# A change to a kernel

A Trainium2 kernel in raw Bass for eight cores. Each change is traced through the code before it is run; then its result is given, and at the end why.

## The reference

~~~python
import numpy as np
import jax
import jax.numpy as jnp
def _softmax(x, axis=-1):
    return jax.nn.softmax(x, axis=axis)
def _gelu(x):
    return jax.nn.gelu(x, approximate=True)
def _silu(x):
    return jax.nn.silu(x)
def _sigmoid(x):
    return jax.nn.sigmoid(x)
def _layernorm(x, axis=-1, eps=1e-05):
    m = jnp.mean(x, axis=axis, keepdims=True)
    v = jnp.var(x, axis=axis, keepdims=True)
    return (x - m) / jnp.sqrt(v + eps)
def _scatter_add(tgt, idx, src, axis=0):
    return tgt.at[idx].add(src)
def _segment_sum(src, seg, n):
    return jax.ops.segment_sum(src, seg, n)
kernel_name = 'mk_adaln_d1_jaxref_r4_1bcd97'
def setup_inputs(seed: int=0):
    np.random.seed(seed)
    _w = jnp.asarray
    def _L0_attn_setup():
        import jax, jax.numpy as jnp
        import numpy as np
        B, T, K, H = (2, 512, 256, 16)
        key = jax.random.key(seed)
        ks = jax.random.split(key, 9)
        sc = 0.02
        return {'x': jax.random.normal(ks[0], (B, T, K), dtype=jnp.float32), 'Wq_w': jax.random.normal(ks[1], (K, K), dtype=jnp.float32) * sc, 'Wq_b': jax.random.normal(ks[2], (K,), dtype=jnp.float32) * sc, 'Wk_w': jax.random.normal(ks[3], (K, K), dtype=jnp.float32) * sc, 'Wk_b': jax.random.normal(ks[4], (K,), dtype=jnp.float32) * sc, 'Wv_w': jax.random.normal(ks[5], (K, K), dtype=jnp.float32) * sc, 'Wv_b': jax.random.normal(ks[6], (K,), dtype=jnp.float32) * sc, 'Wo_w': jax.random.normal(ks[7], (K, K), dtype=jnp.float32) * sc, 'Wo_b': jax.random.normal(ks[8], (K,), dtype=jnp.float32) * sc}
    _L0_attn_in = _L0_attn_setup()
    def _L0_ffn_setup():
        import jax, jax.numpy as jnp
        import numpy as np
        E = 8
        K = 2
        D = 256
        B, N = (4, 1024)
        DC = 128
        key = jax.random.key(seed)
        ks = jax.random.split(key, 6)
        x = jax.random.normal(ks[0], (B, N, D), jnp.float32)
        cond = jax.random.normal(ks[1], (B, N, DC), jnp.float32)
        mask = jnp.ones((B, N), jnp.float32)
        W_shared = jax.random.normal(ks[2], (D, D), jnp.float32) * 0.02
        W_expert = jax.random.normal(ks[3], (D, D), jnp.float32) * 0.02
        W_gate = jax.random.normal(ks[4], (D, E - 1), jnp.float32) * 0.02
        bias = jnp.zeros((D,), jnp.float32)
        return dict(x=x, cond=cond, mask=mask, W_shared=W_shared, W_expert=W_expert, W_gate=W_gate, bias=bias)
    _L0_ffn_in = _L0_ffn_setup()
    _L0_c = _w((lambda *s: np.random.randn(*s).astype(np.float32) * 0.05)(4, 256))
    _L0_wmod = _w((lambda *s: np.random.randn(*s).astype(np.float32) * 0.05)(256, 6 * 256) * 256 ** (-0.5))
    _d = {'L0_attn_x': _L0_attn_in['x'], 'L0_attn_Wq_w': _L0_attn_in['Wq_w'], 'L0_attn_Wq_b': _L0_attn_in['Wq_b'], 'L0_attn_Wk_w': _L0_attn_in['Wk_w'], 'L0_attn_Wk_b': _L0_attn_in['Wk_b'], 'L0_attn_Wv_w': _L0_attn_in['Wv_w'], 'L0_attn_Wv_b': _L0_attn_in['Wv_b'], 'L0_attn_Wo_w': _L0_attn_in['Wo_w'], 'L0_attn_Wo_b': _L0_attn_in['Wo_b'], 'L0_ffn_cond': _L0_ffn_in['cond'], 'L0_ffn_mask': _L0_ffn_in['mask'], 'L0_ffn_W_shared': _L0_ffn_in['W_shared'], 'L0_ffn_W_expert': _L0_ffn_in['W_expert'], 'L0_ffn_W_gate': _L0_ffn_in['W_gate'], 'L0_ffn_bias': _L0_ffn_in['bias'], 'L0_c': _L0_c, 'L0_wmod': _L0_wmod}
    _x0 = _d['L0_attn_x']
    _d['L0_attn_x'] = jax.random.normal(jax.random.fold_in(jax.random.key(seed), 1), (4, 1024, 256), dtype=_x0.dtype)
    del _x0
    return _d
def reference(L0_attn_x, L0_attn_Wq_w, L0_attn_Wq_b, L0_attn_Wk_w, L0_attn_Wk_b, L0_attn_Wv_w, L0_attn_Wv_b, L0_attn_Wo_w, L0_attn_Wo_b, L0_ffn_cond, L0_ffn_mask, L0_ffn_W_shared, L0_ffn_W_expert, L0_ffn_W_gate, L0_ffn_bias, L0_c, L0_wmod):
    def _L0_attn_ref(x, Wq_w, Wq_b, Wk_w, Wk_b, Wv_w, Wv_b, Wo_w, Wo_b):
        import jax, jax.numpy as jnp
        import numpy as np
        B, T, K, H = (2, 512, 256, 16)
        b, t, k = x.shape
        h = H
        s = k // h
        q = x @ Wq_w.T + Wq_b
        kk = x @ Wk_w.T + Wk_b
        v = x @ Wv_w.T + Wv_b
        q = q.reshape(b, t, h, s).transpose(0, 2, 1, 3)
        kk = kk.reshape(b, t, h, s).transpose(0, 2, 1, 3)
        v = v.reshape(b, t, h, s).transpose(0, 2, 1, 3)
        dot = jnp.einsum('bhqd,bhkd->bhqk', q, kk)
        causal = jnp.tril(jnp.ones((t, t), dtype=bool))
        dot = jnp.where(causal, dot, -jnp.inf)
        dot = dot / jnp.sqrt(jnp.asarray(k, dot.dtype))
        attn = jax.nn.softmax(dot, axis=-1)
        out = jnp.einsum('bhqk,bhkd->bhqd', attn, v)
        out = out.transpose(0, 2, 1, 3).reshape(b, t, k)
        return out @ Wo_w.T + Wo_b
    def _L0_ffn_ref(x, cond, mask, W_shared, W_expert, W_gate, bias):
        import jax, jax.numpy as jnp
        import numpy as np
        E = 8
        K = 2
        D = 256
        B, N = (4, 1024)
        DC = 128
        b, n, d = x.shape
        T = b * n
        xf = x.reshape(T, d)
        scores = jax.nn.softmax(xf @ W_gate, axis=-1)
        expert_weights, _ = jax.lax.top_k(scores, K)
        expert_weights = expert_weights / expert_weights.sum(-1, keepdims=True)
        expert_indices = (jnp.arange(T * K) % E).reshape(T, K)
        te = expert_indices.reshape(-1)
        w = expert_weights.reshape(-1)
        capacity = K * T // E
        order = jnp.argsort(te, stable=True)
        sorted_e = te[order]
        hist = jnp.bincount(te, length=E)
        starts = jnp.concatenate([jnp.zeros((1,), hist.dtype), jnp.cumsum(hist)[:-1]])
        pos = jnp.arange(T * K) - starts[sorted_e]
        valid = pos < capacity
        dest = jnp.where(valid, sorted_e * capacity + pos, E * capacity)
        tok = order // K
        gathered = jnp.zeros((E * capacity + 1, d), x.dtype).at[dest].set(xf[tok])
        gathered = gathered[:-1]
        y = gathered @ W_expert.T
        contrib = w[order][:, None] * y[jnp.minimum(dest, E * capacity - 1)]
        moe_out = jnp.zeros((T, d), x.dtype).at[tok].add(jnp.where(valid[:, None], contrib, 0.0))
        shared = xf @ W_shared.T
        out = (shared + moe_out + bias).reshape(b, n, d)
        return out
    x = L0_attn_x
    mod = (_silu(L0_c) @ L0_wmod).reshape(L0_c.shape[0], 6, 1, -1)
    sa, ca, ga, sb, cb, gb = (mod[:, 0], mod[:, 1], mod[:, 2], mod[:, 3], mod[:, 4], mod[:, 5])
    ga = (2 * (ga >= 0) - 1) * jnp.maximum(jnp.abs(ga), 0.25)
    gb = (2 * (gb >= 0) - 1) * jnp.maximum(jnp.abs(gb), 0.25)
    h = _layernorm(x, axis=-1) * (1 + ca) + sa
    x = x + ga * _L0_attn_ref(h, L0_attn_Wq_w, L0_attn_Wq_b, L0_attn_Wk_w, L0_attn_Wk_b, L0_attn_Wv_w, L0_attn_Wv_b, L0_attn_Wo_w, L0_attn_Wo_b)
    h = _layernorm(x, axis=-1) * (1 + cb) + sb
    x = x + gb * _L0_ffn_ref(h, L0_ffn_cond, L0_ffn_mask, L0_ffn_W_shared, L0_ffn_W_expert, L0_ffn_W_gate, L0_ffn_bias)
    return x
_drawn_inputs = setup_inputs
def setup_inputs(seed=0):
    import zlib
    import numpy as np
    out = dict(_drawn_inputs(seed))
    spreads = {'L0_ffn_bias': (0.0, 0.31)}
    factors = {'L0_attn_Wq_w': 8.0,
     'L0_attn_Wq_b': 8.0,
     'L0_attn_Wk_w': 8.0,
     'L0_attn_Wk_b': 8.0,
     'L0_attn_Wv_w': 8.0,
     'L0_attn_Wv_b': 8.0,
     'L0_attn_Wo_w': 8.0,
     'L0_attn_Wo_b': 8.0,
     'L0_ffn_W_gate': 8.0}
    for name, (base, spread) in spreads.items():
        noise = np.random.default_rng([zlib.crc32(name.encode()), seed]).standard_normal(out[name].shape)
        drawn = base * np.exp(spread * noise) if base else spread * noise
        out[name] = jnp.asarray(drawn.astype(out[name].dtype))
    for name, factor in factors.items():
        out[name] = (out[name] * factor).astype(out[name].dtype)
    return out
~~~

## The kernel

This version passes the check below. Parts that the changes do not touch are left out, as marked.

~~~python
from contextlib import ExitStack
import concourse.bass as bass
from concourse import mybir
from concourse.alu_op_type import AluOpType as ALU
ACT = mybir.ActivationFunctionType
AX = mybir.AxisListType
F32 = mybir.dt.float32
BF16 = mybir.dt.bfloat16
P = 128
CORES = 8
B, T, D = 4, 1024, 256
SHARE = CORES // B
OWN = T // SHARE
H, DH = 16, 16
KT = D // P
NJ = T // P
XN = 2
OT = P // SHARE
NI = OWN // P
NC = 2
CJ, CI = NJ // NC, NI // NC
CK, CQ = T // NC, OWN // NC
BANK = 512
HG = 4
NG = H // HG
GROUPS = NC * NG
HT = H // KT
E_GATE = 7
# ... lines 29 to 31 left out
MASKED = -1.0e38
NPARTS = 3
Q_PARTS = (1, 2, 0, 0, 0, 1)
# ... lines 35 to 41 stand in the diff
TAIL = ALL_ROWS - ROWS
MOD_SA, MOD_CA, MOD_GA, MOD_SB, MOD_CB, MOD_GB = range(6)
def key_blocks():
    tiles = [[] for _ in range(NC)]
    for i in range(NI):
        seen = (i + 1) * 2 * P
        for piece, key0 in enumerate(range(0, seen, BANK)):
            keys = min(BANK, seen - key0)
            heads = BANK // keys
            tiles[i // CI] += [(i, piece, h, heads, key0, keys) for h in range(0, HG, heads)]
    return tiles
MAX_TILES = key_blocks()
PIECES = 1 + max(x[1] for c in MAX_TILES for x in c)
UNITS = [(c, t, j, max(0, OT * j - CQ * c), CQ - max(0, OT * j - CQ * c), j >= CJ * c)
         for c in range(NC) for t in range(NG) for j in range(CJ * (c + 1))]
NU = len(UNITS)
FIRST_UNIT = {g: next(u for u, x in enumerate(UNITS) if NG * x[0] + x[1] == g) for g in range(GROUPS)}
LAST_UNIT = {g: max(u for u, x in enumerate(UNITS) if NG * x[0] + x[1] == g) for g in range(GROUPS)}
# ... lines 60 to 62 left out
QK_ORDER = (("k", 0), ("q", 0), ("k", 1), ("q", 1))
def group(c, t):
    return NG * c + t
# ... lines 66 to 72 stand in the diff
    v 0 1, modc 1, h 1 0, h 1 1, part 0 3 2, store 0 3 1, score 0 0 0, score 0 1 0, score 0 0 1, qk 1 0, v 1 0,
    store 0 3 2, late, store 1 0 0, store 1 0 1, qk 1 1, score 0 0 2, score 0 0 3, score 0 1 1,
    score 0 0 4, store 1 0 2, store 1 1 0, score 0 0 5, score 0 1 2, split 0 0 0, store 1 1 1, part 1 0 1, qk 1 3,
    part 1 0 2, part 1 1 1, bvo, qk 1 2, store 1 1 2, m 0 0, split 0 0 1, store 1 3 0, split 0 0 2, part 1 1 2,
    split 0 0 3, split 0 0 4, part 1 2 1, score 0 1 3, score 0 1 4, score 0 1 5, v 1 1, split 0 1 0,
    split 0 1 1,
attend 0, split 0 1 2, split 0 1 3, split 0 1 4, score 0 2 0, score 0 2 1, store 1 2 0, store 1 2 1,
attend 1, store 1 2 2, score 0 2 2, score 0 2 3,
attend 2, score 0 2 4, part 1 2 2,
# ... lines 82 to 135 left out
PLAN = [tuple(int(x) if x.isdigit() else x for x in step.split()) for step in ORDER.replace("\n", " ").split(",")]
# ... lines 137 to 157 left out
    return ("part", *arg, 1) if what == "qk" and arg[0] == 0 else tile
# ... lines 159 to 161 left out
def banks():
    first, last = PLAN.index(("attend", 0)), PLAN.index(("weigh", NU - 1))
    bank, before, held, in_scores, turn = {}, {}, {}, {}, {"first": 0, "beside": 0, "last": 0}
# ... lines 165 to 169 left out
        bank[x], before[x] = n, held.get(n)
# ... lines 171 to 175 left out
def adaln_block(nc, x, xo, c_t, wmod, wq_t, wk_t, wv_t, wo_t, wse_t, wgate, bqkv_t, rows, drop_key, out):
    with ExitStack() as ctx:
        def sb(name, shape, dt=F32):
            return ctx.enter_context(nc.sbuf_tensor(name, shape, dt))
        def pb(name, shape, dt=F32):
            return ctx.enter_context(nc.psum_tensor(name, shape, dt))
        def sem(name):
            return ctx.enter_context(nc.semaphore(name))
# ... lines 184 to 199 left out
        silu = sb("silu", [P, KT])
        silu_b = sb("silu_b", [P, KT, P])
        modc = sb("modc", [P, 2, 2, KT])
        gate_bc = sb("gate_bc", [P, 2, D])
        gsign = sb("gsign", [P, 2, D])
        gabs = sb("gabs", [P, 2, D])
# ... lines 206 to 212 stand in the diff
        xs = sb("xs", [P, NJ, D])
        xn = sb("xn", [P, NJ, D])
        ht = sb("ht", [P, KT, T])
        stats = [sb("ln0_st", [P, NJ, 6]), sb("ln1_st", [P, NI, 6])]
        mv = [sb("ln0_mv_", [P, NJ, 2]), sb("ln1_mv_", [P, NI, 2])]
        ve = [sb("ln0_ve", [P, NJ]), sb("ln1_ve", [P, NI])]
        rstd = [sb("ln0_rs", [P, NJ]), sb("ln1_rs", [P, NI])]
        stage = [sb(f"stage{n}", [P, CK if n % 2 == 0 else CQ]) for n in range(4)]
        rest = [sb(f"rest{n}", [P, CK if n % 2 == 0 else CQ]) for n in range(4)]
        parts = [[sb(f"parts{c}_{n}", [P, NPARTS, CK if n % 2 == 0 else CQ], BF16) for n in range(4)] for c in range(NC)]
        v = sb("v", [P, NJ, H, DH + 1])
        qs = sb("qs", [ALL_ROWS, NC, H, CQ], BF16)
        ks = sb("ks", [ALL_ROWS, H, T], BF16)
# ... lines 226 to 232 stand in the diff
        on = sb("on", [P, NI, H, DH])
        ont = sb("ont", [P, NI, KT, P])
        x1 = sb("x1", [P, NI, D])
        xn2 = sb("xn2", [P, NI, D])
        ht2 = sb("ht2", [P, KT, OWN])
# ... lines 238 to 256 left out
        x_loaded = [sem(f"x_loaded{n}") for n in range(NJ // XN)]
        c_loaded = sem("c_loaded")
        wm_loaded = [sem(f"wm_loaded{n}") for n in range(2)]
        wk_loaded = sem("wk_loaded")
        wq_loaded = sem("wq_loaded")
        wv_loaded = sem("wv_loaded")
        k_cleared = sem("k_cleared")
# ... lines 264 to 270 stand in the diff
        slot_dropped = sem("slot_dropped")
        bv_spread = sem("bv_spread")
        drop_loaded = sem("drop_loaded")
# ... lines 274 to 281 left out
        tile_act = sem("tile_act")
# ... lines 283 to 287 left out
        part_ready = [[sem(f"part{p}_ready{c}") for p in range(NPARTS)] for c in range(NC)]
# ... lines 289 to 307 left out
        def bank_of(tile):
            return work[BANK_OF[tile]]
        block = ctx.enter_context(nc.Block())
        @block.sync
        def _(sp):
            def store(c, n, part):
                which, mt = QK_ORDER[n]
                heads = slice(mt * HT, (mt + 1) * HT)
# ... lines 316 to 358 left out
        def _(pool):
            def consts():
# ... lines 361 to 365 left out
                for m in (ident, ident_b):
                    pool.affine_select(out=m[:, :], in_=m[:, :], compare_op=ALU.not_equal, fill=1.0, base=0,
                                       pattern=[[-1, P]], channel_multiplier=1).then_inc(pool_const, 1)
                pool.affine_select(out=mask_b[:, :], in_=mask_b[:, :], compare_op=ALU.is_ge, fill=MASKED, base=1,
                                   pattern=[[-1, 2 * P]], channel_multiplier=2).then_inc(pool_const, 1)
                pool.memset(v[:, :, :, DH:DH + 1], 1.0).then_inc(pool_const, 1)
            def rstd_of(s, c):
                n = 1 if s else CJ
                rows_of = slice(n * c, n * c + n)
# ... lines 375 to 392 left out
            def gates():
                taken(pool, ("gbc",))
                pool.tensor_scalar(gsign[:, :, :], gate_bc[:, :, :], 0.0, 2.0, ALU.is_ge, ALU.mult).then_inc(gate_step, 1)
                pool.wait_ge(gate_step, 1)
                pool.tensor_scalar(gsign[:, :, :], gsign[:, :, :], 1.0, None, ALU.subtract).then_inc(gate_step, 1)
# ... lines 398 to 403 left out
            def scale(n):
# ... lines 405 to 411 left out
                elif n == 1:
                    for k in range(KT):
                        pool.tensor_tensor(wse_g[:, k, :, :], wse[:, k, :, :],
                                           gate_bc[:, 1:2, :].to_broadcast([P, 2, D]), ALU.mult).then_inc(scaled, 1)
                else:
                    pool.wait_ge(scaled, 1)
                    for c in range(NC):
                        to = x1[:, CI * c:CI * c + CI, :]
                        pool.tensor_tensor(to, to, gbias[:, 0:1, :].to_broadcast([P, CI, D]),
                                           ALU.add).then_inc(wo_biased, 1)
            def add_bias(i):
                pool.wait_ge(xn_ready[1][i], 1)
                pool.tensor_tensor(x1[:, i, :], x1[:, i, :], gbias[:, 1, :], ALU.add).then_inc(ffn_biased, 1)
            def mask_unit(u):
                pool.wait_ge(exp_done, u + 1)
# ... lines 427 to 432 stand in the diff
                pool.affine_select(out=rows_of, in_=rows_of, compare_op=ALU.not_equal, fill=MASKED,
                                   base=K_ROW - 1, pattern=[[1, T // (SHARE * QB)], [0, SHARE * QB]],
                                   channel_multiplier=-1).then_inc(k_banded, 1)
                pool.wait_ge(q_cleared, 1)
                pool.affine_select(out=q_tail[:, :], in_=q_tail[:, :], compare_op=ALU.is_ge, fill=0.0,
                                   base=QB - QB * K_ROW - 1, pattern=[[-1, OWN]], channel_multiplier=QB
                                   ).then_inc(q_banded, 1)
# ... lines 440 to 445 stand in the diff
                elif what == "part" and arg[0] == 1:
                    (rest_of if arg[2] == 1 else third_part)(arg[1])
                elif what == "gbc":
                    gates()
                elif what == "scale":
                    scale(*arg)
                elif what == "norm" and arg[0] == 1 and arg[1] < LAST_I:
                    i = arg[1]
                    pool.wait_ge(ln_rstd[1][i], 2)
                    pool.tensor_scalar(xn2[:, i, :], x1[:, i, :], mv[1][:, i, 0:1], rstd[1][:, i:i + 1],
                                       ALU.subtract, ALU.mult).then_inc(xn_ready[1][i], 1)
# ... lines 457 to 461 left out
        def _(act):
            def modulate(c, k):
# ... lines 464 to 467 left out
                act.activation(ht[:, k, c * CK:(c + 1) * CK], bank_of(("h", c, k)), ACT.Identity,
                               bias=modc[:, 0, 0, k:k + 1], scale=modc[:, 0, 1, k:k + 1]).then_inc(tile_act, 1)
            def modulate2(i, k):
# ... lines 471 to 474 left out
                act.activation(ht2[:, k, i * P:(i + 1) * P], bank_of(("h2", i, k))[:, 0:P], ACT.Identity,
                               bias=modc[:, 1, 0, k:k + 1], scale=modc[:, 1, 1, k:k + 1]).then_inc(tile_act, 1)
            def first_part(c, n):
                which, mt = QK_ORDER[n]
                bias = bqk[:, 0 if which == "q" else 1, mt:mt + 1]
# ... lines 480 to 482 left out
                act.activation(parts[c][n][:, 0, :], bank, ACT.Identity, bias=bias).then_inc(part_ready[c][0], 1)
                if c == 1:
                    act.activation(stage[n][:, :], bank, ACT.Identity, bias=bias).then_inc(tile_act, 1)
            def second_part(n):
                act.wait_ge(rest_ready, n + 1)
                act.activation(parts[1][n][:, 1, :], rest[n][:, :], ACT.Copy).then_inc(part_ready[1][1], 1)
            def values(c, n):
# ... lines 490 to 493 left out
                act.activation(v[:, j:j + 2, :, 0:DH], bank_of(("v", c, n)).rearrange("p (j h d) -> p j h d", j=2, d=DH),
                               ACT.Copy).then_inc(tile_act, 1)
            def exps(u):
                c, t, j, first, width, masked = UNITS[u]
                if u >= NP_BUF:
                    act.wait_ge(pv_done, u - NP_BUF + 1)
                act.wait_ge(st_mm, u + 1)
                act.activation(probs[u % NP_BUF][:, :, 0:width], ps_t[u % 2][:, :, 0:width], ACT.Exp,
# ... lines 502 to 519 stand in the diff
                               q_tail[M_ROW:ALL_ROWS, c * CQ:(c + 1) * CQ].rearrange("p (o n) -> p o n", o=1)
                               .to_broadcast([TAIL, H, CQ]), ACT.Copy).then_inc(q_tailed[c], 1)
# ... lines 522 to 528 stand in the diff
                elif what == "h" and taker((what, *arg)) == "act":
                    modulate(*arg)
                elif what == "h2" and taker((what, *arg)) == "act":
                    modulate2(*arg)
                elif what == "qk":
                    first_part(*arg)
                elif what == "part" and arg[0] == 1 and arg[2] == 1:
# ... lines 536 to 538 left out
                elif what == "gbc":
                    tile_wait(act, ("gbc",))
                    act.activation(gate_bc[:, :, :].rearrange("p e d -> p (e d)"), bank_of(("gbc",)),
                                   ACT.Copy).then_inc(tile_act, 1)
# ... lines 543 to 550 left out
                elif what == "on" and taker((what, *arg)) == "act":
                    i, k = arg
                    tile_wait(act, ("on", i, k))
                    act.activation(ont[:, i, k, :], bank_of(("on", i, k))[:, 0:P], ACT.Copy).then_inc(tile_act, 1)
                elif what == "gsoft":
                    i, = arg
                    act.wait_ge(g_step[i], 1)
                    act.activation(lexp[:, i, 0:E_GATE], bank_of(("gate", i))[:, 0:E_GATE], ACT.Exp, bias=lmin[:, i:i + 1],
                                   accum_out=lsum[:, i:i + 1]).then_inc(tile_act, 1)
        @block.vector
        def _(dve):
            def statistics(s, src, i, c):
                dve.bn_stats(stats[s][:, i, :], src).then_inc(ln_stats[s][c], 1)
            def rows_of(i):
# ... lines 565 to 584 left out
            def modulation(half):
                tile_wait(dve, ("modc", half))
                bank = bank_of(("modc", half))
                dve.tensor_copy(modc[:, half, 0, :], bank[:, 0:KT]).then_inc(mod_step, 1)
                dve.tensor_scalar(modc[:, half, 1, :], bank[:, KT:2 * KT], 1.0, None, ALU.add).then_inc(tile_dve, 1)
            def modulate2(i, k):
# ... lines 591 to 593 left out
                dve.tensor_scalar(ht2[:, k, i * P:(i + 1) * P], bank_of(("h2", i, k))[:, 0:P], modc[:, 1, 1, k:k + 1],
                                  modc[:, 1, 0, k:k + 1], ALU.mult, ALU.add).then_inc(tile_dve, 1)
            def modulate(c, k):
# ... lines 597 to 599 left out
                dve.tensor_scalar(ht[:, k, c * CK:(c + 1) * CK], bank_of(("h", c, k)), modc[:, 0, 1, k:k + 1],
                                  modc[:, 0, 0, k:k + 1], ALU.mult, ALU.add).then_inc(tile_dve, 1)
            def parts_of(n, part):
                which, mt = QK_ORDER[n]
                to = parts[0][n]
                if part == 1:
                    bias = bqk[:, 0 if which == "q" else 1, mt:mt + 1]
                    wide = CK if which == "k" else CQ
                    dve.wait_ge(part_ready[0][0], n + 1)
                    dve.scalar_tensor_tensor(out=rest[n][:, :], in0=bank_of(("qk", 0, n))[:, 0:wide], scalar=bias,
                                             in1=to[:, 0, :], op0=ALU.add, op1=ALU.subtract).then_inc(tile_dve, 1)
                    taken(dve, ("qk", 0, n))
                    dve.tensor_copy(to[:, 1, :], rest[n][:, :]).then_inc(part_ready[0][1], 1)
                else:
                    dve.wait_ge(part_ready[0][1], n + 1)
                    dve.tensor_tensor(to[:, 2, :], rest[n][:, :], to[:, 1, :],
                                      ALU.subtract).then_inc(part_ready[0][2], 1)
            def maximum(c, t, k):
                i, piece, h0, heads, key0, keys = MAX_TILES[c][k]
                tile_wait(dve, ("score", c, t, k))
                dve.tensor_reduce(mpart[:, t % 2, h0:h0 + heads, i - CI * c, piece],
                                  bank_of(("score", c, t, k))[:, 0:heads * keys].rearrange("p (h n) -> p h n", h=heads),
# ... lines 622 to 644 stand in the diff
                bank = bank_of(("turn", c, t))[:, 0:CI * P].rearrange("p (i h r) -> p i h r", i=CI, h=HG)
                g = group(c, t)
                dve.reciprocal(rec[:, g, :, :], bank[:, :, :, DH]).then_inc(rec_ready, 1)
                dve.wait_ge(rec_ready, g + 1)
                dve.tensor_tensor(on[:, CI * c:CI * c + CI, HG * t:HG * t + HG, :], bank[:, :, :, 0:DH],
                                  rec[:, g, :, :].rearrange("p i (h o) -> p i h o", o=1).to_broadcast([P, CI, HG, DH]),
                                  ALU.mult).then_inc(tile_dve, 1)
            def output(i, k):
# ... lines 653 to 657 left out
                dve.tensor_tensor(x1[:, i, :], bank_of(("wo", i, k))[:, 0:D], x1[:, i, :], ALU.add).then_inc(tile_dve, 1)
            def gate_top(*blocks):
# ... lines 660 to 669 left out
                for i in blocks:
                    dve.wait_ge(g_step[i], 4)
                    dve.tensor_tensor(tsum[:, i:i + 1], top8[:, i, 0:1], top8[:, i, 1:2], ALU.add).then_inc(g_step[i], 1)
# ... lines 673 to 679 left out
                for i in blocks:
                    dve.wait_ge(g_step[i], 7)
                    dve.tensor_tensor(wsum[:, i:i + 1], wtop[:, i, 0:1], wtop[:, i, 1:2], ALU.add).then_inc(g_step[i], 1)
            def base(i):
# ... lines 684 to 688 left out
                dve.tensor_tensor(y[:, i, :], bank_of(("ffn", i, 0))[:, 0:D], x1[:, i, :], ALU.add).then_inc(tile_dve, 1)
            def finish(i):
                taken(dve, ("ffn", i, 0))
                tile_wait(dve, ("ffn", i, 1))
                dve.wait_ge(g_step[i], 8)
                dve.scalar_tensor_tensor(out=res[:, i, :], in0=bank_of(("ffn", i, 1))[:, 0:D], scalar=wsum[:, i:i + 1],
                                         in1=y[:, i, :], op0=ALU.mult, op1=ALU.add).then_inc(tile_dve, 1)
            def consts():
                dve.memset(k_tail[:, :], 0.0).then_inc(k_cleared, 1)
                dve.memset(q_tail[:, :], 1.0).then_inc(q_cleared, 1)
                dve.memset(mpart[:, :, :, :, :], MASKED).then_inc(dve_const, 1)
                dve.memset(score[:, :, E_GATE:], -1.0).then_inc(dve_const, 1)
# ... lines 701 to 718 stand in the diff
                                q_tail[M_ROW:ALL_ROWS, c * CQ:(c + 1) * CQ].rearrange("p (o n) -> p o n", o=1)
                                .to_broadcast([TAIL, H, CQ])).then_inc(q_tailed[c], 1)
            def silu_of_c():
                dve.wait_ge(silu_step, 1)
                dve.tensor_scalar(ect[:, :], ect[:, :], 1.0, None, ALU.add).then_inc(silu_step, 1)
                dve.wait_ge(silu_step, 2)
                dve.reciprocal(ect[:, :], ect[:, :]).then_inc(silu_step, 1)
                dve.wait_ge(silu_step, 3)
                dve.tensor_tensor(silu[:, :], ct[:, :], ect[:, :], ALU.mult).then_inc(silu_step, 1)
            consts()
# ... lines 729 to 739 stand in the diff
                elif what == "stats":
                    first_norm(*arg)
                elif what == "stats2":
# ... lines 743 to 756 left out
                elif what == "spread":
                    dve.wait_ge(silu_step, 4)
                    dve.tensor_copy(silu_b[:, :, :], silu[:, :].rearrange("p (k o) -> p k o", o=1)
                                    .to_broadcast([P, KT, P])).then_inc(silu_step, 1)
                    dve.wait_ge(wk_loaded, 32)
                    dve.tensor_copy(bv_b[:, :, :], bqkv[:, 2, :].rearrange("p (k o) -> p k o", o=1)
                                    .to_broadcast([P, KT, P])).then_inc(bv_spread, 1)
                elif what == "bvo":
                    tile_wait(dve, ("bvo",))
                    dve.tensor_tensor(bob_bc[:, 0, :], bob_bc[:, 0, :], bank_of(("bvo",))[:, 0:D],
                                      ALU.add).then_inc(tile_dve, 1)
# ... lines 768 to 797 left out
        def _(pe):
# ... lines 799 to 802 left out
            def modulation(half):
# ... lines 804 to 808 left out
                for m in ((MOD_SB, MOD_CB) if half else (MOD_SA, MOD_CA)):
                    for f in range(KT):
                        for k in range(KT):
                            mm = pe.matmul(bank[:, n:n + 1], wm[:, k, m, f * P:(f + 1) * P], silu[:, k:k + 1],
# ... lines 813 to 815 left out
            def spread_gates():
# ... lines 817 to 819 left out
                for e, m in enumerate((MOD_GA, MOD_GB)):
                    for k in range(KT):
                        mm = pe.matmul(bank[:, e * D:(e + 1) * D], silu_b[:, k, :], wm[:, k, m, :],
                                       start=(k == 0), stop=(k == KT - 1))
                mm.then_inc(tile_mm, 1)
            def value_bias():
# ... lines 826 to 828 left out
                for k in range(KT):
                    mm = pe.matmul(bank[:, 0:D], bv_b[:, k, :], wo[:, k, :], start=(k == 0), stop=(k == KT - 1))
                mm.then_inc(tile_mm, 1)
            def transpose_h(c, k):
                bank = claim(("h", c, k))
                for q in range(CJ):
                    pe.wait_ge(xn_ready[0][c], q + 1)
                    mm = pe.transpose(bank[:, q * P:(q + 1) * P], xn[:, CJ * c + q, k * P:(k + 1) * P], ident[:, :])
                mm.then_inc(tile_mm, 1)
            def project_qk(c, n):
# ... lines 839 to 841 left out
                for k in range(KT):
                    taken(pe, ("h", c, k))
                    keys = ht[:, k, c * CK:(c + 1) * CK]
                    if which == "k":
                        mm = pe.matmul(bank, wk[:, k, mt * P:(mt + 1) * P], keys, start=(k == 0), stop=(k == KT - 1))
                    else:
                        mm = pe.matmul(bank[:, 0:CQ], wq[:, k, mt * P:(mt + 1) * P],
                                       keys.rearrange("p (n s) -> p n s", s=SHARE)[:, :, 0],
                                       start=(k == 0), stop=(k == KT - 1))
                mm.then_inc(tile_mm, 1)
            def values(c, n):
# ... lines 853 to 855 left out
                for i in range(2):
                    j = CJ * c + 2 * n + i
                    for k in range(KT):
                        mm = pe.matmul(bank[:, i * D:(i + 1) * D], ht[:, k, j * P:(j + 1) * P], wv[:, k, :],
                                       start=(k == 0), stop=(k == KT - 1))
                mm.then_inc(tile_mm, 1)
            def scores(c, t, k):
                i, piece, h0, heads, key0, keys = MAX_TILES[c][k]
                if k == 0:
# ... lines 865 to 867 left out
                    if t == 0:
                        pe.wait_ge(q_tailed[c], 1)
                        pe.wait_ge(slot_dropped, 1)
# ... lines 871 to 873 left out
                for h in range(heads):
                    mm = pe.matmul(bank[:, h * keys:(h + 1) * keys], qs[:, c, HG * t + h0 + h, q0:q0 + P],
                                   ks[:, HG * t + h0 + h, key0:key0 + keys],
                                   start=(h == 0), stop=(h == heads - 1 and not diagonal))
                if diagonal:
                    to = bank[:, 0:heads * keys].rearrange("p (h n) -> p h n", h=heads)[:, :, keys - 2 * P:keys]
                    mm = pe.matmul(to, ident_b[:, :], mask_b[:, :].rearrange("p (o n) -> p o n", o=1)
                                   .to_broadcast([P, heads, 2 * P]), start=False, stop=True)
                mm.then_inc(tile_mm, 1)
# ... lines 883 to 890 stand in the diff
                if u == FIRST_UNIT[group(c, t)]:
                    taken(pe, ("m", c, t))
                if u < 2:
# ... lines 894 to 898 left out
                for h in range(HG):
                    mm = pe.matmul(ps_t[u % 2][:, h, 0:width], ks[:, HG * t + h, j * P:(j + 1) * P],
                                   qs[:, c, HG * t + h, first:CQ], start=True, stop=True)
                mm.then_inc(st_mm, 1)
            def weigh(u):
                c, t, j, first, width, masked = UNITS[u]
# ... lines 905 to 912 left out
                for h in range(HG):
                    mm = pe.matmul(ps_o[32 * h:32 * h + DH + 1, first:CQ], v[:, j, HG * t + h, :],
                                   probs[u % NP_BUF][:, h, 0:width], start=(j == 0), stop=(u == LAST_UNIT[g]))
                mm.then_inc(pv_done, 1)
            def turn(c, t):
# ... lines 918 to 920 left out
                for i in range(CI):
                    mm = pe.transpose(bank[:, i * P:(i + 1) * P], ot[:, g % 2, i * P:(i + 1) * P], ident[:, :])
# ... lines 923 to 948 left out
            def gate_logits(i):
# ... lines 950 to 952 left out
                for k in range(KT):
                    mm = pe.matmul(bank[:, 0:E_GATE], ht2[:, k, i * P:(i + 1) * P], wg[:, k, :],
# ... lines 955 to 966 left out
            def fill(n):
# ... lines 968 to 1007 left out
def kernel(L0_attn_x, L0_attn_Wq_w, L0_attn_Wq_b, L0_attn_Wk_w, L0_attn_Wk_b, L0_attn_Wv_w, L0_attn_Wv_b,
# ... lines 1009 to 1022 left out
    shared = {
# ... lines 1024 to 1028 left out
        "rows": np.concatenate([np.asarray(a) for a in (L0_attn_Wo_b, L0_ffn_bias)]).reshape(1, 2 * D),
    }
    x_all, c_all = np.asarray(L0_attn_x), np.asarray(L0_c)
    in_maps = []
    for core in range(CORES):
        b, parity = divmod(core, SHARE)
        own, other = x_all[b, parity::SHARE], x_all[b, 1 - parity::SHARE]
# ... lines 1036 to 1042 stand in the diff
            for n, a in in_maps[0].items()}
    args["out"] = nc.dram_tensor("out", (OWN, D), F32, kind="ExternalOutput").ap()
    adaln_block(nc, **args)
    r = run_bass_kernel_spmd(nc, in_maps, core_ids=list(range(CORES)))
    both = [np.stack([r.results[SHARE * b + parity]["out"] for parity in range(SHARE)], 1) for b in range(B)]
    return np.stack([x.reshape(T, D) for x in both])
~~~

## The check

Each version is built for the chip and then run in the instruction-level simulator with its race detector on. The run must end, and the outputs must be finite and agree with the reference within bounds. A version can fail by a data race, a semaphore race, a deadlock, NaN or inf, wrong values, a read of memory that it has not written, or a refusal by the build. The simulator fills memory that was never written with NaN and refuses most reads of bytes that still belong to an earlier tile. The race detector takes semaphore waits and drains, with what follows from them, as order. Queue order serves between TensorE's matmuls and transposes, except in the row-tile case below; on another engine it does not order a compute instruction's write after an earlier compute instruction's read, whatever the distance. It also counts as data races, when nothing orders them, two engines on one PSUM bank and 32-partition quadrant, reads included; two matmuls from different row tiles of one tiling mode into one bank and quadrant; and two Pool instructions in which different Q7 cores both read or both write the same 16 partitions, the cores being counted from each operand's start partition. A wait on an engine's compute instruction covers its earlier compute instructions. Most reads of SBUF or PSUM bytes last written under another tensor's name are refused, padding included.

## Change 1, to the kernel above

~~~diff
--- before.py
+++ after.py
@@ -35,7 +35,7 @@
 K_PARTS = (0, 0, 0, 1, 2, 1)
 ROWS = DH * len(Q_PARTS)
 M_ROW = ROWS
-MROWS = NPARTS
+MROWS = HG * NPARTS
 QB = 64
 K_ROW = M_ROW + MROWS
 ALL_ROWS = K_ROW + OWN // QB
@@ -66,7 +66,7 @@
 def masked_before(u):
     return sum(x[5] for x in UNITS[:u + 1])
 ORDER = """
-fill 0, silu, band, ones, k_tails 0 8, k_tails 8 4, stats 0, k_tails 12 4, norm 0 0, rstd 0 0, store 0 0 0,
+fill 0, silu, band, k_tails 0, k_tails 1, k_tails 2, stats 0, k_tails 3, norm 0 0, rstd 0 0, store 0 0 0,
     q_tails 0, q_tails 1, modc 0, h 0 0, h 0 1, drop_key, spread, part 0 0 1, part 0 0 2, store 0 0 1, store 0 0 2, store 0 1 0, part 0 1 1, store 0 1 1, store 0 1 2, fill 1,
     fill 2, part 0 1 2, part 0 2 1, stats 1, qk 0 0, rstd 0 1, qk 0 1, qk 0 2, part 0 2 2,
     norm 0 1, store 0 2 0, qk 0 3, store 0 3 0, store 0 2 1, part 0 3 1, store 0 2 2, gbc, v 0 0,
@@ -206,7 +206,8 @@
         ident = sb("ident", [P, P])
         ident_b = sb("ident_b", [P, P], BF16)
         mask_b = sb("mask_b", [P, 2 * P], BF16)
-        drop = sb("drop", [P, 1])
+        drop = sb("drop", [P, HG])
+        of_head = sb("of_head", [P, HG])
         k_tail = sb("k_tail", [P, T], BF16)
         q_tail = sb("q_tail", [P, OWN], BF16)
         nhalf = sb("nhalf", [P, CJ])
@@ -226,7 +227,7 @@
         mpart = sb("mpart", [P, 2, HG, CI, PIECES])
         mx = sb("mx", [P, 2, HG * CI])
         mrest = sb("mrest", [P, 2, HG * CI])
-        m3 = sb("m3", [P, 2, HG * CI, MROWS], BF16)
+        m3 = sb("m3", [P, 2, CI, HG, NPARTS], BF16)
         probs = [sb(f"probs{i}", [P, HG, CQ]) for i in range(NP_BUF)]
         ot = sb("ot", [P, 2, CQ])
         rec = sb("rec", [P, GROUPS, CI, HG])
@@ -264,7 +265,7 @@
         q_cleared = sem("q_cleared")
         k_banded = sem("k_banded")
         q_banded = sem("q_banded")
-        k_ones = sem("k_ones")
+        head_step = sem("head_step")
         k_tailed_act = sem("k_tailed_act")
         k_tailed_dve = sem("k_tailed_dve")
         q_tailed = [sem(f"q_tailed{c}") for c in range(NC)]
@@ -427,6 +428,15 @@
                 pr = probs[u % NP_BUF][:, :, 0:OT]
                 pool.affine_select(out=pr, in_=pr, compare_op=ALU.is_ge, fill=0.0, base=1,
                                    pattern=[[0, HG], [2, OT]], channel_multiplier=-1).then_inc(mask_done, 1)
+            def heads_rows():
+                pool.memset(of_head[:, :], 1.0).then_inc(head_step, 1)
+                pool.wait_ge(head_step, 1)
+                pool.affine_select(out=of_head[:, :], in_=of_head[:, :], compare_op=ALU.is_ge, fill=0.0, base=-M_ROW,
+                                   pattern=[[-NPARTS, HG]], channel_multiplier=1).then_inc(head_step, 1)
+                pool.wait_ge(head_step, 2)
+                pool.affine_select(out=of_head[:, :], in_=of_head[:, :], compare_op=ALU.is_ge, fill=0.0,
+                                   base=M_ROW + NPARTS - 1, pattern=[[NPARTS, HG]], channel_multiplier=-1
+                                   ).then_inc(head_step, 1)
             def band():
                 pool.wait_ge(k_cleared, 1)
                 rows_of = k_tail[:, :].rearrange("p (b n) -> p b n", n=SHARE * QB)
@@ -440,6 +450,7 @@
             consts()
             for what, *arg in PLAN:
                 if what == "band":
+                    heads_rows()
                     band()
                 elif what == "rstd":
                     rstd_of(*arg)
@@ -502,18 +513,22 @@
                                scale=SCORE_SCALE).then_inc(exp_done, 1)
             def maxima_rows(c, t):
                 tile_wait(act, ("m", c, t))
-                act.activation(qs[M_ROW:M_ROW + MROWS, c, HG * t:HG * (t + 1), :].rearrange("p h n -> p (h n)"),
-                               bank_of(("m", c, t)).bitcast(BF16)[M_ROW:M_ROW + MROWS, :], ACT.Copy).then_inc(tile_act, 1)
+                act.activation(qs[M_ROW:M_ROW + MROWS, c, HG * t:HG * (t + 1), :],
+                               bank_of(("m", c, t)).bitcast(BF16)[M_ROW:M_ROW + MROWS, 0:CQ]
+                               .rearrange("p (o n) -> p o n", o=1).to_broadcast([MROWS, HG, CQ]), ACT.Copy
+                               ).then_inc(tile_act, 1)
             def group_out(g):
                 act.wait_ge(pv_done, LAST_UNIT[g] + 1)
                 if g >= 2:
                     tile_wait(act, ("turn", (g - 2) // NG, (g - 2) % NG))
                 act.activation(ot[:, g % 2, :], ps_o[:, 0:CQ], ACT.Copy).then_inc(po_evac, 1)
-            def k_tails(first, heads):
-                act.wait_ge(k_ones, 1)
-                act.activation(ks[M_ROW:ALL_ROWS, first:first + heads, :],
+            def k_tails(h):
+                act.wait_ge(k_banded, 1)
+                act.wait_ge(head_step, 3)
+                act.activation(ks[M_ROW:ALL_ROWS, h:H:HG, :],
                                k_tail[M_ROW:ALL_ROWS, :].rearrange("p (o n) -> p o n", o=1)
-                               .to_broadcast([TAIL, heads, T]), ACT.Copy).then_inc(k_tailed_act, 1)
+                               .to_broadcast([TAIL, NG, T]), ACT.Identity, bias=of_head[M_ROW:ALL_ROWS, h:h + 1]
+                               ).then_inc(k_tailed_act, 1)
             def q_tails(c):
                 act.wait_ge(q_banded, 1)
                 act.activation(qs[M_ROW:ALL_ROWS, c, :, :],
@@ -522,7 +537,7 @@
             act.wait_ge(c_loaded, 16)
             act.activation(ect[:, :], ct[:, :], ACT.Exp, scale=-1.0).then_inc(silu_step, 1)
             for what, *arg in PLAN:
-                if what == "k_tails" and arg[0] == 0:
+                if what == "k_tails" and arg[0] < 2:
                     k_tails(*arg)
                 elif what == "q_tails" and arg[0] == 1:
                     q_tails(*arg)
@@ -622,23 +637,23 @@
                                   AX.X, ALU.max).then_inc(tile_dve, 1)
             def split_maxima(c, t, step):
                 b = t % 2
-                pieces, p3 = mpart[:, b, :, :, :].rearrange("p h i a -> p (h i) a"), m3[:, b, :, :]
-                least, left = mx[:, b, :], mrest[:, b, :]
+                pieces, p3 = mpart[:, b, :, :, :], m3[:, b, :, :, :].rearrange("p i h r -> p h i r")
+                least, left = (x[:, b, :].rearrange("p (h i) -> p h i", h=HG) for x in (mx, mrest))
                 if step == 0:
                     taken(dve, ("score", c, t, len(MAX_TILES[c]) - 1))
                     ins = dve.tensor_reduce(least, pieces, AX.X, ALU.max, negate=True)
                 elif step == 1:
                     if group(c, t) >= 2:
                         tile_wait(dve, ("m", (group(c, t) - 2) // NG, (group(c, t) - 2) % NG))
-                    ins = dve.tensor_reduce(p3[:, :, 0], pieces, AX.X, ALU.max, negate=True)
+                    ins = dve.tensor_reduce(p3[:, :, :, 0], pieces, AX.X, ALU.max, negate=True)
                 elif step == 2:
                     dve.wait_ge(m_step[b], M_STEPS * (group(c, t) // 2) + 2)
-                    ins = dve.tensor_tensor(left, least, p3[:, :, 0], ALU.subtract)
+                    ins = dve.tensor_tensor(left, least, p3[:, :, :, 0], ALU.subtract)
                 elif step == 3:
-                    ins = dve.tensor_tensor(p3[:, :, 1], least, p3[:, :, 0], ALU.subtract)
+                    ins = dve.tensor_tensor(p3[:, :, :, 1], least, p3[:, :, :, 0], ALU.subtract)
                 elif step == 4:
                     dve.wait_ge(m_step[b], M_STEPS * (group(c, t) // 2) + 4)
-                    ins = dve.tensor_tensor(p3[:, :, 2], left, p3[:, :, 1], ALU.subtract)
+                    ins = dve.tensor_tensor(p3[:, :, :, 2], left, p3[:, :, :, 1], ALU.subtract)
                 ins.then_inc(m_step[b], 1)
             def turn(c, t):
                 tile_wait(dve, ("turn", c, t))
@@ -701,18 +716,18 @@
                 dve.memset(ps_o[:, 0:CQ], 0.0).then_inc(dve_const, 1)
             def drop_slot():
                 dve.wait_ge(drop_loaded, 16)
-                dve.wait_ge(k_tailed_act, 1)
+                dve.wait_ge(k_tailed_act, 2)
                 dve.wait_ge(k_tailed_dve, 2)
-                dve.tensor_copy(ks[M_ROW:ALL_ROWS, :, 1:2], drop[M_ROW:ALL_ROWS, :].rearrange("p (h o) -> p h o", o=1)
-                                 .to_broadcast([TAIL, H, 1])).then_inc(slot_dropped, 1)
-            def ones():
+                dve.tensor_copy(ks[M_ROW:ALL_ROWS, :, 1:2].rearrange("p (t h) o -> p t (h o)", h=HG),
+                                drop[M_ROW:ALL_ROWS, :].rearrange("p (o h) -> p o h", o=1)
+                                .to_broadcast([TAIL, NG, HG])).then_inc(slot_dropped, 1)
+            def k_tails(h):
                 dve.wait_ge(k_banded, 1)
-                dve.memset(k_tail[M_ROW:M_ROW + MROWS, :], 1.0).then_inc(k_ones, 1)
-            def k_tails(first, heads):
-                dve.wait_ge(k_ones, 1)
-                dve.tensor_copy(ks[M_ROW:ALL_ROWS, first:first + heads, :],
-                                k_tail[M_ROW:ALL_ROWS, :].rearrange("p (o n) -> p o n", o=1)
-                                .to_broadcast([TAIL, heads, T])).then_inc(k_tailed_dve, 1)
+                dve.wait_ge(head_step, 3)
+                dve.tensor_scalar(ks[M_ROW:ALL_ROWS, h:H:HG, :],
+                                  k_tail[M_ROW:ALL_ROWS, :].rearrange("p (o n) -> p o n", o=1)
+                                  .to_broadcast([TAIL, NG, T]), of_head[M_ROW:ALL_ROWS, h:h + 1], None, ALU.add
+                                  ).then_inc(k_tailed_dve, 1)
             def q_tails(c):
                 dve.wait_ge(q_banded, 1)
                 dve.tensor_copy(qs[M_ROW:ALL_ROWS, c, :, :],
@@ -729,11 +744,9 @@
             for what, *arg in PLAN:
                 if what == "silu":
                     silu_of_c()
-                elif what == "ones":
-                    ones()
                 elif what == "drop_key":
                     drop_slot()
-                elif what == "k_tails" and arg[0] > 0:
+                elif what == "k_tails" and arg[0] >= 2:
                     k_tails(*arg)
                 elif what == "q_tails" and arg[0] == 0:
                     q_tails(*arg)
@@ -883,8 +896,9 @@
             def transpose_maxima(c, t):
                 bank = claim(("m", c, t)).bitcast(BF16)
                 pe.wait_ge(m_step[t % 2], M_STEPS * (group(c, t) // 2 + 1))
-                for n in range(HG * CI):
-                    mm = pe.transpose(bank[M_ROW:M_ROW + MROWS, n * P:(n + 1) * P], m3[:, t % 2, n, :], ident_b[:, :])
+                for i in range(CI):
+                    mm = pe.transpose(bank[M_ROW:M_ROW + MROWS, i * P:(i + 1) * P],
+                                      m3[:, t % 2, i, :, :].rearrange("p h r -> p (h r)"), ident_b[:, :])
                 mm.then_inc(tile_mm, 1)
             def attend(u):
                 c, t, j, first, width, masked = UNITS[u]
@@ -1036,7 +1050,9 @@
         if parity == 0:
             other = np.concatenate([other[:1], other[:-1]])
         pairs = np.stack([own, other], 1).reshape(T, D)
-        drop_key = np.array([[1.0]] * MROWS + [[0.0]] * (TAIL - MROWS - 1) + [[0.0 if parity else MASKED]], np.float32)
+        drop_key = np.zeros((TAIL, HG), np.float32)
+        drop_key[0:MROWS] = np.repeat(np.eye(HG), NPARTS, 0)
+        drop_key[TAIL - 1] = 0.0 if parity else MASKED
         in_maps.append(dict(shared, x=pairs, xo=rows(own), c_t=columns(c_all[b]), drop_key=drop_key))
     nc = bacc.Bacc("TRN2", target_bir_lowering=False, num_devices=1)
     args = {n: nc.dram_tensor(n, a.shape, mybir.dt.from_np(a.dtype), kind="ExternalInput").ap()
~~~

### Trace

1. The diff, in order.
 - Constants: MROWS 3 -> HG*NPARTS = 12. ROWS = 96 and M_ROW = 96, so K_ROW goes 99 -> 108, ALL_ROWS 107 -> 116 and TAIL 11 -> 20.
 - ORDER: `ones` is gone; `k_tails first heads` becomes `k_tails 0..3`.
 - Buffers: drop becomes [P,4], of_head [P,4] is new, m3 becomes [P,2,CI,HG,NPARTS].
 - Semaphores: k_ones is replaced by head_step.
 - Pool: heads_rows() is added before band().
 - ACT: maxima_rows broadcasts 12 rows over the heads; k_tails adds an of_head bias; it takes h 0 and 1.
 - DVE: split_maxima indices change, drop_slot changes, ones() is removed, k_tails takes h 2 and 3 as an add.
 - PE: transpose_maxima makes CI transposes of 12 columns.
 - Host: drop_key is (20,4).

2. Sizes of the new maxima path. NI = 4, CI = 2, CQ = 256. In transpose_maxima, i = 0 writes bf16 columns 0:128 and i = 1 writes 128:256 at partitions 96..107, from `m3[:, t % 2, i, :, :]` flattened to [128,12]. The ACT reader takes `[M_ROW:M_ROW + MROWS, 0:CQ]`, exactly those 256 columns, and broadcasts to [12,4,256]. Runs are even and aligned, so the 2-byte transpose pairs land at their own addresses. A bf16 read of PSUM by ScalarE is legal under the Trainium skill's PSUM page. Start partition 96 is a quadrant start.

3. split_maxima. m3 seen as "p h i r" gives [128,4,2] per part, matching least and left at "(h i)". All three elements per (h,i) pair across r, in the half b that the transposes read, are written by steps 1, 3 and 4 before the PE wait on `M_STEPS * (group // 2 + 1)`. The read of p3 part 0 in step 2 waits for value +2, and step 4 waits for +4. Step 3 reads the same part 0 under the earlier wait. This closes.

4. head_step. Pool: memset gives 1, wait 1, select gives 2, wait 2, select gives 3. ACT and DVE wait for 3. Row p is kept for column h when p >= 96+3h and p <= 98+3h: h = 0 gives 96..98, h = 1 gives 99..101, h = 3 gives 105..107. Elsewhere it is 0. The values are as intended.

5. k_tails. `ks[M_ROW:ALL_ROWS, h:H:HG, :]` is [20,4,1024] for heads h, h+4, h+8, h+12. Four calls cover 16 heads. k_tailed_act reaches 2 and k_tailed_dve reaches 2, the values drop_slot waits for. On DVE, k_tails 2 and 3 both stand ahead of drop_key in ORDER, so no cycle arises. On Pool, heads_rows has only its own waits and band waits for k_cleared, incremented in DVE's consts. The pointer scalar and the input both start at partition 96, one quadrant. No deadlock is visible.

6. drop_slot. Output ks column 1 as [20,4,4] and drop as [20,1,4] broadcast to [20,4,4], h innermost on both sides. Host rows 0..11 are the repeated identity; row 19 holds the drop flag. The line loading drop is left out; host shape (20,4) fits drop[96:116].

7. The removed ones(). It was `dve.memset(k_tail[M_ROW:M_ROW + MROWS, :], 1.0)`, after band. Question: did it only set the value 1, or did it also erase something? band runs `compare_op=ALU.not_equal, fill=MASKED, base=K_ROW - 1, pattern=[[1, 8],[0, 128]], channel_multiplier=-1`, so the fill goes where K_ROW - 1 + b - p = 0, that is p = K_ROW - 1 + b.
 - Old: b = 0 fills partition 98 on keys 0..127, inside 96..98, and ones() then overwrote it with 1.
 - New: b = 0 fills partition 107 on keys 0..127; b = 1 fills 108 on keys 128..255; b = 7 fills 114 on keys 896..1023.
 Partition 107 is M_ROW + 11, the last maxima row. Nothing printed writes k_tail after band.

8. Is partition 107 harmless because the query side is zero there? q_tail keeps 1.0 where QB - QB*K_ROW - 1 + QB*p - n >= 0, i.e. n < 64*(p - 107). At p = 107 that is n < 0, so the row is 0 everywhere; at p = 108, n < 64; at p = 115, n < 512. So while score tiles are computed, row 107 contributes 0 * -1e38 = 0. The maxima come out right.

9. After maxima_rows, however, qs rows 96..107 are overwritten for group t. Row 107 holds head 3, part 2: `left - p3[:, :, :, 1]`, the third bf16 piece of the negated maximum. It is broadcast to all four heads. On the key side, k_tails writes k_tail + of_head. For keys 0 and 2..127, row 107 becomes MASKED for h = 0, 1, 2 and MASKED + 1 = MASKED in bf16 for h = 3. drop_slot repairs only key 1.

10. attend(0): c = 0, t = 0, j = 0, keys 0..127. Its matmul slices `ks[:, HG * t + h, j * P:(j + 1) * P]` and `qs[:, c, HG * t + h, first:CQ]` over all 116 rows, with row 107 included. The product is residual * -1e38. An fp32 maximum needs about 24 bits, so three 8-bit pieces leave a third piece that is usually nonzero, of either sign. For a maximum of order 1 to 10 the residual is roughly 1e-7 to 1e-5. The term is then about ±1e31 to ±1e33, finite in fp32.

11. exps(0) applies Exp with SCORE_SCALE to that. Where the residual is negative the argument is a huge positive number and the result is inf. Where it is positive, keys 0 and 2..127 get 0. With 256 queries in unit 0 some residuals are negative. probs then holds inf; weigh(0) multiplies by v, whose signs differ, and by the column of ones. The numerator is ±inf and the denominator inf. reciprocal gives 0 and inf * 0 gives NaN in on, thence to x1 and the output.

12. Does anything stop this earlier? mask_unit's affine_select touches only columns of the diagonal region (`0:OT`, 64 queries) and keeps part of it. Queries past 64 in unit 0 stay as computed. No other writer of ks rows 96..115 is printed.

13. Remaining places: the maxima_rows write to rows 99..107 follows the group's score matmuls through the score tiles, the split and the m tile, so it does not race their reads. of_head and drop grow by a few bytes per partition. Queue order on ACT between k_tails and later work needs nothing new, since PE waits on slot_dropped, itself behind both k_tailed semaphores.

14. Weighing. Orders, shapes, partitions and counts hold on the printed lines. The fault is the b = 0 stripe of band at partition K_ROW - 1 = 107, which ones() used to overwrite and which now meets the third maximum piece. It does not depend on schedule and should surface at the first exp as inf, then NaN. Finite wrong values would need every such residual to be non-negative, which is very unlikely. The forecast is inf or NaN.

Verdict before the run: it produces NaN or inf (chance of passing: 4 in 100).

### Result

The version produced NaN or inf.

~~~text
NonfiniteError: dt.float32@ps_t0_set:[[1024, 128], [1, 1024]]_acted has 58420 nonfinite elements, 44.5709228515625%
~~~

## Trying a fix

Steps 7 to 11 found it: the b = 0 stripe of `band` on row 107. In `ps_t0`, 58420 is 127 x 4 x 115: the keys 0..127 without key 1, HG heads and 115 of 256 queries with negative residuals. A repair must leave row 107 zero.

~~~diff
--- before.py
+++ after.py
@@ -440,7 +440,7 @@
             def band():
                 pool.wait_ge(k_cleared, 1)
-                rows_of = k_tail[:, :].rearrange("p (b n) -> p b n", n=SHARE * QB)
+                rows_of = k_tail[:, SHARE * QB:T].rearrange("p (b n) -> p b n", n=SHARE * QB)
                 pool.affine_select(out=rows_of, in_=rows_of, compare_op=ALU.not_equal, fill=MASKED,
-                                   base=K_ROW - 1, pattern=[[1, T // (SHARE * QB)], [0, SHARE * QB]],
+                                   base=K_ROW, pattern=[[1, T // (SHARE * QB) - 1], [0, SHARE * QB]],
                                    channel_multiplier=-1).then_inc(k_banded, 1)
                 pool.wait_ge(q_cleared, 1)
~~~

The select now covers keys 128..1023 only, and its seven stripes still fall on rows 108..114, so every needed mask stays. Row 107 keeps the zero of the DVE memset, and `of_head` gives it 1 for head 3 alone. No semaphore count or buffer size changes. The residual risk is a second fault hidden by the early stop, in the later groups or the output comparison; the printed layouts and waits show none. Chance of passing: 90 in 100.

The patched version passed the check.

The pass confirms that moving the select past block 0 cures the fault. The patched version was not run on a chip. It adds no order and gives up nothing of the change, since the b = 0 stripe met no nonzero `q_tail` entry. "A repair must leave row 107 zero" holds for `k_tail`; in `ks` that row is 1 for head 3. The two edited lines were tested only together.

## Why change 1 failed

The rule comes from the code: every row of the sliced contraction contributes, so a stray finite fill that is left in it is harmless where the other operand is zero in every product that meets it, and otherwise enters the sum. Before the change the removed `ones()` protected these lines: it overwrote the stray stripe, which then lay on row 98, with 1.0. Nothing was lost by that, since block 0 needs no mask from `band()`. A chip would be harmed too, since the code's own arithmetic overflows there.

The trace in hindsight. The forecast was right, and steps 7 to 11 reach the real cause, which the patched version's pass bears out. Step 11 says "The numerator is ±inf"; where several infinite probabilities meet `v` values of both signs, the sum is already NaN (not run). Step 13 says "write to rows 99..107"; the slice `M_ROW:M_ROW + MROWS` is 96..107. The residual sizes in step 10 and the sign mix in step 11 were estimates; that 115 of 256 queries have a negative piece is inferred from the total. Step 6 rests on the left-out load of `drop`; the patched version keeps that buffer and passes.

To carry over. When a change widens or moves contraction rows and drops an initialising write, recompute every fill's start partition, and check whether the dropped write also erased a stray sentinel that a newly nonzero operand row would now multiply.
